# A change to a kernel

A Trainium2 kernel in raw Bass. Each change is traced through the code before it is run; then its result is given, and at the end why.

## The inputs

From the reference program:

~~~python
kernel_name = 'mk_seq_postln_d1_jaxref_r2_29f903'
_drawn_inputs = setup_inputs
def setup_inputs(seed: int=0):
    np.random.seed(seed)
    _w = jnp.asarray
    def _L0_attn_setup():
        import jax, jax.numpy as jnp
        import numpy as np
        B, S, D = (8, 2048, 512)
        H, DK, DV, L = (8, 64, 64, 128)
        key = jax.random.key(seed)
        ks = jax.random.split(key, 6)
        x = jax.random.normal(ks[0], (B, S, D), dtype=jnp.float32)
        sd = 1.0 / np.sqrt(D)
        Wq = jax.random.normal(ks[1], (D, H * DK), dtype=jnp.float32) * sd
        Wk = jax.random.normal(ks[2], (D, H * DK), dtype=jnp.float32) * sd
        Wv = jax.random.normal(ks[3], (D, H * DV), dtype=jnp.float32) * sd
        betas = jax.random.normal(ks[4], (1, H, 1, DV), dtype=jnp.float32)
        Wo = jax.random.normal(ks[5], (H * DV, D), dtype=jnp.float32) * (1.0 / np.sqrt(H * DV))
        return {'x': x, 'Wq': Wq, 'Wk': Wk, 'Wv': Wv, 'betas': betas, 'Wo': Wo}
    _L0_attn_in = _L0_attn_setup()
    def _L0_ffn_setup():
        import jax, jax.numpy as jnp
        import numpy as np
        EPS = 1e-05
        def _quantize(W):
            gamma = jnp.mean(jnp.abs(W))
            return jnp.clip(jnp.round(W / (gamma + EPS)), -1.0, 1.0)
        key = jax.random.key(seed)
        k_x, k_w1, k_b1, k_w2, k_b2 = jax.random.split(key, 5)
        n_embd = 512
        d_ff = 4 * n_embd
        B, S = (4, 2048)
        bound1 = 1.0 / np.sqrt(n_embd)
        bound2 = 1.0 / np.sqrt(d_ff)
        x = jax.random.normal(k_x, (B, S, n_embd), dtype=jnp.float32)
        W1 = jax.random.uniform(k_w1, (d_ff, n_embd), jnp.float32, -bound1, bound1)
        b1 = jax.random.uniform(k_b1, (d_ff,), jnp.float32, -bound1, bound1)
        W2 = jax.random.uniform(k_w2, (n_embd, d_ff), jnp.float32, -bound2, bound2)
        b2 = jax.random.uniform(k_b2, (n_embd,), jnp.float32, -bound2, bound2)
        return {'x': x, 'W1': W1, 'b1': b1, 'W2': W2, 'b2': b2}
    _L0_ffn_in = _L0_ffn_setup()
    _d = {'L0_attn_x': _L0_attn_in['x'], 'L0_attn_Wq': _L0_attn_in['Wq'], 'L0_attn_Wk': _L0_attn_in['Wk'], 'L0_attn_Wv': _L0_attn_in['Wv'], 'L0_attn_betas': _L0_attn_in['betas'], 'L0_attn_Wo': _L0_attn_in['Wo'], 'L0_ffn_W1': _L0_ffn_in['W1'], 'L0_ffn_b1': _L0_ffn_in['b1'], 'L0_ffn_W2': _L0_ffn_in['W2'], 'L0_ffn_b2': _L0_ffn_in['b2']}
    _x0 = _d['L0_attn_x']
    _d['L0_attn_x'] = jax.random.normal(jax.random.fold_in(jax.random.key(seed), 1), (8, 1024, 512), dtype=_x0.dtype)
    del _x0
    return _d
def setup_inputs(seed=0):
    import zlib
    import numpy as np
    out = dict(_drawn_inputs(seed))
    spreads = {}
    factors = {'L0_ffn_b1': 43.484, 'L0_ffn_b2': 64.0}
    for name, (base, spread) in spreads.items():
        noise = np.random.default_rng([zlib.crc32(name.encode()), seed]).standard_normal(out[name].shape)
        drawn = base * np.exp(spread * noise) if base else spread * noise
        out[name] = jnp.asarray(drawn.astype(out[name].dtype))
    for name, factor in factors.items():
        out[name] = (out[name] * factor).astype(out[name].dtype)
    return out
~~~

## The kernel

This version passes the check below. Parts that the changes do not touch are left out, as marked.

~~~python
from contextlib import ExitStack
import concourse.bass as bass
import concourse.mybir as mybir
ALU = mybir.AluOpType
ACT = mybir.ActivationFunctionType
F32 = mybir.dt.float32
F16 = mybir.dt.float16
BF16 = mybir.dt.bfloat16
U32 = mybir.dt.uint32
AX_X = mybir.AxisListType.X
AX_XY = mybir.AxisListType.XY
P = 128
EXPONENT = 0x7F800000
EPS = 1e-5
TG = 2
LIVE = 2
NX = 4
NH32 = 4
PIECES = 4
NBLOCKS = 32
SEMAPHORES = """
    ident half ident16 ones bload
    wmax wrow wchain wall wscale wsplit_hi wsplit thr_row thr_all thr_chain threshold wsum above below below_pool
    wturn wput bias_turn bias_col bias_max bias_row bias_cell bias_all hs_chain hscale gate_exp gate_chain gates
    amax amax_row amax_cell amax_all xscale sc0 sc1 sc2
# ... lines 26 to 32 stand in the diff
    B, S, D = x.shape
    H, DV = betas.shape[1], betas.shape[3]
    DK = Wq.shape[1] // H
    F = W1.shape[0]
    KT = D // P
    FT = F // P
    NPAIR = H * DK // P
    NSEG = S // P
    GT = TG * P
    NG = B // TG * NSEG
    DV1 = DV + 1
    assert DK == DV == 64 and D == 512 and H == 8 and B % (TG * LIVE) == 0 and S % P == 0
    ctx = ExitStack()
    with ctx:
        def sb(name, shape, dt=F32):
            return ctx.enter_context(nc.sbuf_tensor(name, shape, dt))
        sem = {n: ctx.enter_context(nc.semaphore("s_" + n)) for n in SEMAPHORES.split()}
        s_raw = [ctx.enter_context(nc.semaphore(f"s_raw{i}")) for i in range(8)]
# ... lines 51 to 56 stand in the diff
        w_hi = {n: sb(f"w{n}_hi", [P, KT, D], F16) for n in "kqvo"}
        w_lo = {n: sb(f"w{n}_lo", [P, KT, D], F16) for n in "kqvo"}
        w1t = sb("w1t", [P, KT, F], F16)
        w2t = sb("w2t", [P, FT, D], F16)
        arena = sb("arena", [P, 4, 2048], F32)
        ident32 = sb("ident32", [P, P])
        ident16 = sb("ident16", [P, P], F16)
        minus16 = sb("minus16", [P, P], F16)
# ... lines 65 to 73 left out
        rows = sb("rows", [P, NX, TG, D])
# ... lines 75 to 80 left out
        sq_t = sb("sq_t", [P, NPAIR, GT])
# ... lines 82 to 84 left out
        v_hi = sb("v_hi", [P, TG, D], F16)
        v_lo = sb("v_lo", [P, TG, D], F16)
        v1 = sb("v1", [P, TG, H, DV1])
        sk = sb("sk", [P, TG, H * DK])
        prob = sb("prob", [P, TG, H, P])
        pt_hi = sb("pt_hi", [P, TG, H, P], F16)
# ... lines 91 to 99 stand in the diff
        inv_sum = sb("inv_sum", [P, TG, H])
        dot_scale = sb("dot_scale", [P, TG, H])
        inv_den = sb("inv_den", [P, TG, H])
# ... lines 103 to 109 left out
        rstd = sb("rstd", [P, 2, TG])
        flat = arena[:].rearrange("p a b -> p (a b)")
# ... lines 112 to 121 stand in the diff
        W_AT = {n: i for i, n in enumerate("kqvo")}
        INV_W = {"k": 0, "q": 1, "v": 2, "o": 3}
# ... lines 124 to 131 left out
        (G_ALL, G_POW, G_INV, G_SCALE, G_Q, G_K, G_V, G_EXP, G_V11, G_RUN, G_AINV, G_ASCALE, G_WO) = range(13)
        def w(i):
            return ws[:, i:i + 1]
        def gcol(g, i):
            return gs[:, g, i:i + 1]
        W_ORDER = "kvqo"
        SUM_ORDER = [(1, 1), (1, 3), (1, 0), (1, 2), (2, 0), (2, 2), (2, 3), (2, 1)]
        def place(g):
            half, r = divmod(g, LIVE * NSEG)
            seg, live = divmod(r, LIVE)
            return half * LIVE * TG + live * TG, seg, live
        def by_t(g, t):
            return TG * g + t + 1
        def by_half(g, t, half):
            return 4 * g + 2 * t + half + 1
# ... lines 147 to 159 left out
        bank_of = {}
        block = ctx.enter_context(nc.Block())
        @block.tensor
        def _(pe):
            turn = [0]
            bank_free = {}
            def take(job):
                b = 2 + turn[0] % 4
                turn[0] += 1
                bank_of[job] = b
                if b in bank_free:
                    pe.wait_ge(*bank_free[b])
                return b
            def project_qk(g, n, j):
# ... lines 174 to 181 left out
                for c in range(2):
                    cols = slice((2 * j + c) * P, (2 * j + c + 1) * P)
# ... lines 184 to 202 left out
            def scores(g, t):
# ... lines 204 to 210 left out
                toks = slice(t * P, (t + 1) * P)
# ... lines 212 to 221 left out
            def turn_p(g, t, half):
# ... lines 223 to 230 left out
                bank_free[b] = (sem["pt"], by_half(g, t, half))
            def turn_sk(g, t):
                if g >= NG:
                    return
                b = take(("sk", g, t))
                pe.wait_ge(sem["elu"], 4 * g + 2)
                for c in range(NPAIR):
                    ins = pe.transpose(banks[b][:, c * P:(c + 1) * P], sk_t[:, c, t * P:(t + 1) * P], ident32[:])
                ins.then_inc(sem["skturn"], 1)
                bank_free[b] = (sem["skrow"], by_t(g, t))
            def read_memory(g, t):
# ... lines 242 to 260 stand in the diff
                b = take(("pv", g, t))
                ps = banks[b][:].rearrange("p (h v) -> p h v", h=H)
                pe.wait_ge(sem["pt"], by_half(g, t, 1))
                pe.wait_ge(sem["v"], by_t(g, t))
                for h in range(H):
                    cols = slice(h * DV, (h + 1) * DV)
                    at = h % 2 * NPAIR + h // 2
                    pe.matmul(ps[:, h], pt_hi[:, t, at], v_hi[:, t, cols], start=True, stop=False)
                    pe.matmul(ps[:, h], pt_hi[:, t, at], v_lo[:, t, cols], start=False, stop=False)
                    ins = pe.matmul(ps[:, h], pt_lo[:, t, at], v_hi[:, t, cols], start=False, stop=True)
                ins.then_inc(sem["pv"], 1)
                bank_free[b] = (sem["attd"], by_t(g, t))
# ... lines 273 to 323 stand in the diff
                n = 8 * g + j
                ps = banks[n % 2][:].rearrange("p (c t) -> p c t", c=2)
                if n < 2:
# ... lines 327 to 338 stand in the diff
                    return
                own = 6 + t
                toks = slice(t * P, (t + 1) * P)
                if piece == 0 and g:
                    pe.wait_ge(sem["res1"], by_t(g - 1, t))
                elif piece == 0:
# ... lines 345 to 389 left out
            def turn_w(n):
# ... lines 391 to 400 left out
                for j in range(4):
                    cols = slice(j * P, (j + 1) * P)
                    pe.matmul(ps[:, j], wabove[:, n % 2, cols], ident16[:], start=True, stop=False)
                    ins = pe.matmul(ps[:, j], wbelow[:, n % 2, cols], minus16[:], start=False, stop=True)
                ins.then_inc(sem["wturn"], 1)
# ... lines 406 to 437 left out
            turn_p(0, 1, 0)
# ... lines 439 to 445 stand in the diff
            turn_w(7)
# ... lines 447 to 456 left out
            for g in range(1, NG + 2):
                ffn_up(g - 2, 6)
# ... lines 459 to 465 stand in the diff
                    turn_w(20)
# ... lines 467 to 469 left out
                ffn_down(g - 2, 0, 1)
# ... lines 471 to 477 stand in the diff
                    turn_w(24)
# ... lines 479 to 491 left out
                ffn_down(g - 2, 1, 1)
# ... lines 493 to 499 stand in the diff
                ffn_down(g - 2, 1, 3)
# ... lines 501 to 510 left out
                turn_p(g, 1, 1)
# ... lines 512 to 518 stand in the diff
        def _(dve):
            def group_max(g):
                if g >= NG:
                    return
                dve.wait_ge(s_x[g % NX], 16 * (g // NX + 1))
                if g == 2:
                    dve.wait_ge(sem["amax_row"], 1)
                elif g > 2:
# ... lines 527 to 555 left out
            def scalars(g, level):
                if g >= NG:
                    return
                _, seg, _ = place(g)
# ... lines 560 to 586 left out
            def qk_split(g, n, j):
# ... lines 588 to 591 left out
                pairs = slice(2 * j, 2 * j + 2)
                count = 4 * g + 2 * (n == "q") + j + 1
                hi, lo = (q_hi, q_lo) if n == "q" else (k_hi, k_lo)
                dve.wait_ge(sem["kq_exp"], count)
                if g:
                    dve.wait_ge(sem["score"], by_t(g - 1, 1))
                dve.scalar_tensor_tensor(out=lo[:, pairs], in0=ps, scalar=2.0 ** -24, in1=hi[:, pairs], op0=ALU.mult,
# ... lines 599 to 605 stand in the diff
                dve.scalar_tensor_tensor(out=dst, in0=exp_tmp[:], scalar=1.0, in1=relu_tmp[:], op0=ALU.min,
                                         op1=ALU.add).then_inc(sem["elu"], 1)
            def v_split(g, t):
                if g >= NG:
                    return
                dve.wait_ge(sem["v1"], by_t(g, t))
                if g:
                    dve.wait_ge(sem["pv"], by_t(g - 1, t))
                dve.scalar_tensor_tensor(out=v_lo[:, t], in0=banks[bank_of["v", g, t]][:], scalar=2.0 ** -24, in1=v_hi[:, t],
                                         op0=ALU.mult, op1=ALU.subtract).then_inc(sem["v"], 1)
            def score_max(g, t, half):
# ... lines 617 to 619 left out
                hs = slice(4 * half, 4 * half + 4)
# ... lines 621 to 629 left out
            def p_split(g, t, half):
# ... lines 631 to 633 left out
                hs = slice(4 * half, 4 * half + 4)
                dve.wait_ge(sem["pt_hi"], by_half(g, t, half))
                dve.scalar_tensor_tensor(out=pt_lo[:, t, hs], in0=ps, scalar=2.0 ** 13, in1=pt_hi[:, t, hs], op0=ALU.mult,
                                         op1=ALU.subtract).then_inc(sem["pt"], 1)
            def invert_sums(g, t):
                if g >= NG:
                    return
                dve.wait_ge(sem["pexp"], by_half(g, t, 1))
                dve.reciprocal(inv_sum[:, t], row_sum[:, t]).then_inc(sem["invsum"], 1)
            def scale_sums(g, t):
# ... lines 644 to 646 left out
                dve.tensor_scalar(dot_scale[:, t], inv_sum[:, t], gcol(g, G_V11), None, ALU.mult).then_inc(sem["mix"], 1)
# ... lines 648 to 664 stand in the diff
                    return
                ps = banks[bank_of["pv", g, t]][:].rearrange("p (h v) -> p h v", h=H)
                dve.wait_ge(sem["mix"], by_t(g, t))
                if g:
                    dve.wait_ge(sem["mixed"], by_t(g - 1, t))
                dve.wait_ge(sem["pv"], by_t(g, t))
                dve.tensor_tensor(att_dot[:, t], ps, dot_scale[:, t].unsqueeze(2).to_broadcast([P, H, DV]),
                                  ALU.mult).then_inc(sem["attd"], 1)
            def mem_add(g, t):
# ... lines 674 to 705 stand in the diff
                r = rows[:, g % NX, t]
                if which == 0:
                    dve.wait_ge(sem["wo"], by_t(g, t))
                    ins = dve.scalar_tensor_tensor(out=r, in0=banks[bank_of["wo", g, t]][:], scalar=gcol(g, G_WO), in1=r,
                                                   op0=ALU.mult, op1=ALU.add)
                else:
                    dve.wait_ge(sem["yb"], by_t(g, t))
# ... lines 713 to 720 left out
            def normalise(g, t, which):
                if not 0 <= g < NG:
                    return
                r = rows[:, g % NX, t]
# ... lines 725 to 738 stand in the diff
                n = 8 * g + j
# ... lines 740 to 745 left out
                if j % 2 == 0:
                    dve.wait_ge(sem["h_hi"], n + 1)
                    dve.tensor_tensor(lo, h32[:, n % NH32], hi, ALU.subtract).then_inc(sem["h_dve"], 1)
# ... lines 749 to 751 left out
            def w_chain(n):
                at = W_ORDER.index(n)
# ... lines 754 to 762 left out
            def w_scale(n):
                at = W_ORDER.index(n)
# ... lines 765 to 768 left out
            def w_split(n, j):
                cols = slice(j * D // 2, (j + 1) * D // 2)
# ... lines 771 to 789 left out
                    dve.wait_ge(sem["wturn"], n - 1)
# ... lines 791 to 885 left out
            p_split(0, 1, 0)
# ... lines 887 to 893 stand in the diff
            x_lo(1, 0)
# ... lines 895 to 908 left out
            for g in range(1, NG + 2):
                h_split(g - 2, 6)
                mem_add(g - 1, 1)
# ... lines 912 to 918 stand in the diff
                    compare(22)
# ... lines 920 to 922 left out
                qk_split(g, "q", 0)
# ... lines 924 to 930 stand in the diff
                    compare(25)
# ... lines 932 to 946 left out
                if g == 1:
# ... lines 948 to 954 stand in the diff
                x_scale(g + 1, 3)
# ... lines 956 to 960 left out
                if (g + 1) % (LIVE * NSEG) < LIVE and LIVE * NSEG <= g + 1 < NG:
                    reset_memory((g + 1) // (LIVE * NSEG), place(g + 1)[2])
# ... lines 963 to 974 left out
                h_split(g - 1, 3)
# ... lines 976 to 982 stand in the diff
                normalise(g, 0, 0)
        @block.scalar
        def _(act):
            def x_hi(g, t):
# ... lines 987 to 991 left out
                act.activation(x_split[:, t, 0:D], rows[:, g % NX, t], ACT.Copy, scale=gcol(g, G_SCALE)).then_inc(sem["x_hi"], 1)
            def qk_split(g, n, j):
# ... lines 994 to 998 left out
                count = 4 * g + 2 * (n == "q") + j + 1
                dst = q_hi if n == "q" else k_hi
# ... lines 1001 to 1004 left out
                scale = gcol(g, G_Q if n == "q" else G_K)
                if g == 0:
                    act.wait_ge(sem["sc1"], 1)
                if count > 1:
                    act.wait_ge(sem["elu"], count - 1)
                act.activation(exp_tmp[:], banks[b][:], ACT.Exp, scale=scale)
                act.activation(relu_tmp[:], banks[b][:], ACT.Relu, scale=scale).then_inc(sem["kq_exp"], 1)
            def v_split(g, t):
                if g >= NG:
                    return
# ... lines 1015 to 1021 stand in the diff
                act.activation(v_hi[:, t], banks[b][:], ACT.Copy, scale=2.0 ** -24)
                act.activation(v1[:, t, :, 0:DV], banks[b][:].rearrange("p (h v) -> p h v", h=H), ACT.Copy,
                               scale=gcol(g, G_V)).then_inc(sem["v1"], 1)
            def exponentials(g, t, half):
                if g >= NG:
                    return
                ps = banks[bank_of["score", g, t, half]][:].rearrange("p (h t) -> p h t", h=4)
                if g:
                    act.wait_ge(sem["pturn"], by_half(g - 1, t, half))
                    act.wait_ge(sem["mix"], by_t(g - 1, t))
                act.wait_ge(sem["exp_bias"], by_half(g, t, half))
                for c in range(NPAIR):
                    at, h = NPAIR * half + c, 2 * c + half
# ... lines 1035 to 1037 left out
            def p_split(g, t, half):
                if g >= NG:
                    return
                ps = banks[bank_of["p", g, t, half]][:].rearrange("p (h t) -> p h t", h=4)
                if g:
                    act.wait_ge(sem["pv"], by_t(g - 1, t))
                act.wait_ge(sem["pturn"], by_half(g, t, half))
                act.activation(pt_hi[:, t, 4 * half:4 * half + 4], ps, ACT.Copy, scale=2.0 ** 13).then_inc(sem["pt_hi"], 1)
            def sk_copy(g, t):
# ... lines 1047 to 1074 stand in the diff
                n = 8 * g + j
                ps = banks[n % 2][:].rearrange("p (c t) -> p c t", c=2)
                if n == 0:
                    act.wait_ge(sem["hscale"], 1)
                    act.wait_ge(sem["wput"], NBLOCKS)
# ... lines 1080 to 1084 left out
                act.wait_ge(sem["ffn1"], n + 1)
# ... lines 1086 to 1090 left out
            def w_split(n, j):
                cols = slice(j * D // 2, (j + 1) * D // 2)
                act.wait_ge(sem["wscale"], W_ORDER.index(n) + 1)
                act.activation(w_hi[n][:, :, cols], raw[n][:, :, cols], ACT.Copy, scale=w(SCALE_W[n])).then_inc(sem["wsplit_hi"], 1)
            def w_sum(m, i):
                dst, src = unread, ffn_raw(m, i)
                if m == 2 and i >= 2:
                    dst, src = unread.rearrange("p (k f) -> p k f", k=KT), for_sum(i)
# ... lines 1099 to 1104 left out
            def put_w(n):
# ... lines 1106 to 1108 left out
                dst = w1t[:, :, f0:f0 + P] if m == 1 else w2t[:, b * 4:b * 4 + 4, i * P:(i + 1) * P]
                if n == 0:
                    act.wait_ge(sem["wsum"], 8)
                act.wait_ge(sem["wturn"], n + 1)
# ... lines 1113 to 1152 left out
            p_split(0, 1, 0)
# ... lines 1154 to 1160 stand in the diff
            for n in range(7, 12):
# ... lines 1162 to 1165 left out
            for g in range(1, NG + 2):
# ... lines 1167 to 1173 stand in the diff
                    put_w(21)
                qk_split(g, "q", 0)
# ... lines 1176 to 1182 stand in the diff
                    put_w(25)
# ... lines 1184 to 1193 left out
                if g == 1:
# ... lines 1195 to 1201 stand in the diff
                p_split(g, 0, 1)
# ... lines 1203 to 1207 left out
                p_split(g, 1, 1)
# ... lines 1209 to 1215 stand in the diff
        def _(pool):
            def fill_memory(half, live):
# ... lines 1218 to 1224 stand in the diff
                    return
                a = att_mem[:, t].rearrange("p h v -> p (h v)")
                b = att_dot[:, t].rearrange("p h v -> p (h v)")
                if first:
                    if g == 0 and t == 0:
                        pool.wait_ge(sem["gates"], 1)
                    pool.wait_ge(sem["attm"], by_half(g, t, 1))
                    pool.tensor_tensor(a, a, gate_in[:], ALU.mult).then_inc(sem["gated"], 1)
# ... lines 1233 to 1236 left out
                pool.tensor_tensor(a, a, b, ALU.add).then_inc(sem["mixed"], 1)
            def inverse_std(g, t, which):
                if not 0 <= g < NG:
                    return
                if g == 0 and t == 0 and which == 0:
                    pool.wait_ge(sem["half"], 2)
                pool.wait_ge(sem[f"mv{which}"], by_t(g, t))
                pool.tensor_scalar(var_eps[:, which, t:t + 1], mean_var[:, which, t, 1:2], EPS, None,
                                   ALU.add).then_inc(sem[f"var{which}"], 1)
# ... lines 1246 to 1248 left out
            def add_bias(g, t):
                if not 0 <= g < NG:
                    return
# ... lines 1252 to 1258 stand in the diff
                    return
# ... lines 1260 to 1263 left out
                pool.tensor_tensor(lo, h32[:, n % NH32], hi, ALU.subtract).then_inc(sem["h_pool"], 1)
# ... lines 1265 to 1271 left out
                    pool.wait_ge(sem["wturn"], n - 1)
                pool.tensor_scalar(wbelow[:, n % 2, :], src, w(BELOW[m]), None, ALU.is_lt).then_inc(sem["below_pool"], 1)
            pool.memset(ident32[:], 0.0).then_inc(sem["half"], 1)
            pool.wait_ge(sem["half"], 1)
            pool.affine_select(out=ident32[:], in_=ident32[:], compare_op=ALU.not_equal, fill=1.0, base=0, pattern=[[-1, P]],
                               channel_multiplier=1).then_inc(sem["ident"], 1)
            pool.memset(minus_half[:], -0.5).then_inc(sem["half"], 1)
# ... lines 1279 to 1323 left out
        def _(sp):
            def load_x(g):
                if g >= NG:
                    return
                b0, seg, _ = place(g)
# ... lines 1329 to 1340 left out
            def load_ffn_w(m, i):
                before = {(1, 2): "k", (1, 3): "q", (2, 0): "v", (2, 1): "o"}.get((m, i))
                if before:
                    sp.wait_ge(sem["wsplit"], 2 * W_ORDER.index(before) + 2)
                if m == 2 and i >= 2:
                    last = 4 * i + 3
                    sp.wait_ge(sem["above"], last + 1)
                    sp.wait_ge(sem["below"], last // 2 + 1)
                    sp.wait_ge(sem["below_pool"], last // 2 + 1)
                if m == 1:
                    src = W1.rearrange("(i f p) d -> i p f d", i=4, p=P)[i]
                    dst = ffn_raw(m, i).rearrange("p (f d) -> p f d", d=D)
                else:
# ... lines 1354 to 1364 stand in the diff
            def turn_x(g, t):
                if g >= NG:
                    return
                sp.wait_ge(sem["x_lo"], by_t(g, t))
# ... lines 1369 to 1374 stand in the diff
                b0, seg, _ = place(g)
                sp.wait_ge(sem["norm1"], by_t(g, t))
                sp.dma_start(out[b0 + t, seg * P:(seg + 1) * P, :], rows[:, g % NX, t]).then_inc(s_out[g % NX][t], 16)
# ... lines 1378 to 1380 left out
            sp.dma_start(gate_in[:], betas.rearrange("a h b v -> (a b) (h v)").rearrange("a n -> (a n)")
                         .partition_broadcast(P)).then_inc(sem["bload"], 16)
            sp.dma_start(b2_all[:], b2.partition_broadcast(P)).then_inc(sem["bload"], 16)
            sp.dma_start(b1_rows[:], b1.rearrange("(f p) -> f p", p=P)).then_inc(sem["bload"], 16)
# ... lines 1385 to 1392 left out
            load_x(2)
# ... lines 1394 to 1410 stand in the diff
                for t in range(TG):
                    sp.wait_ge(s_out[i][t], 16 * (NG // NX))
_INS = ["L0_attn_x", "L0_attn_Wq", "L0_attn_Wk", "L0_attn_Wv", "L0_attn_betas", "L0_attn_Wo",
        "L0_ffn_W1", "L0_ffn_b1", "L0_ffn_W2", "L0_ffn_b2"]
def kernel(**inputs):
# ... lines 1416 to 1420 left out
    for name in _INS:
        a = np.ascontiguousarray(inputs[name])
        arrays[f"in_{name}"] = a
        args.append(nc.dram_tensor(f"in_{name}", a.shape, mybir.dt.from_np(a.dtype), kind="ExternalInput").ap())
    shape = inputs["L0_attn_x"].shape
    args.append(nc.dram_tensor("out_rows", shape, F32, kind="ExternalOutput").ap())
# ... lines 1427 to 1429 left out
~~~

## The check

Each version is built for the chip and then run in the instruction-level simulator with its race detector on. The run must end, and the outputs must be finite and agree with the reference within bounds. A version can fail by a data race, a semaphore race, a deadlock, NaN or inf, wrong values, a read of memory that it has not written, or a refusal by the build. The simulator fills memory that was never written with NaN and refuses most reads of bytes that still belong to an earlier tile. The race detector takes semaphore waits and drains, with what follows from them, as order. Queue order serves between TensorE's matmuls and transposes, except in the row-tile case below; on another engine it does not order a compute instruction's write after an earlier compute instruction's read, whatever the distance. It also counts as data races, when nothing orders them, two engines on one PSUM bank and 32-partition quadrant, reads included; two matmuls from different row tiles of one tiling mode into one bank and quadrant; and two Pool instructions in which different Q7 cores both read or both write the same 16 partitions, the cores being counted from each operand's start partition. A wait on an engine's compute instruction covers its earlier compute instructions. Most reads of SBUF or PSUM bytes last written under another tensor's name are refused, padding included.

## Change 1, to the kernel above

~~~diff
--- before.py
+++ after.py
@@ -26,7 +26,7 @@
     x_hi x_lo kproj qproj kq_exp klo qlo elu vproj v_hi v1 v
     score rowmax exp_bias pexp pturn pt_hi pt skturn skrow
     reset_fill reset mem num den attm invsum mix pv attd gated mixed upd
-    aturn at_hi at wo res0 bn0 mv0 var0 rstd0 norm0 yturn yt_hi yt yb
+    a_hi a_lo wo res0 bn0 mv0 var0 rstd0 norm0 y_hi y_lo yb
     ffn1 relu h_hi h_dve h_pool ffn2 res1 bn1 mv1 var1 rstd1 norm1
 """
 def build_program(nc, x, Wq, Wk, Wv, betas, Wo, W1, b1, W2, b2, out):
@@ -51,6 +51,8 @@
         s_there = [ctx.enter_context(nc.semaphore(f"s_there{i}")) for i in range(2)]
         s_back = [ctx.enter_context(nc.semaphore(f"s_back{i}")) for i in range(2)]
         s_x = [ctx.enter_context(nc.semaphore(f"s_x{i}")) for i in range(NX)]
+        s_at = [ctx.enter_context(nc.semaphore(f"s_at{t}")) for t in range(TG)]
+        s_yt = [ctx.enter_context(nc.semaphore(f"s_yt{t}")) for t in range(TG)]
         s_xt = [ctx.enter_context(nc.semaphore(f"s_xt{t}")) for t in range(TG)]
         s_out = [[ctx.enter_context(nc.semaphore(f"s_out{i}_{t}")) for t in range(TG)] for i in range(NX)]
         banks = [ctx.enter_context(nc.psum_tensor(f"bank{i}", [P, 512], F32)) for i in range(8)]
@@ -91,9 +93,9 @@
         pt_lo = sb("pt_lo", [P, TG, H, P], F16)
         att_mem = sb("att_mem", [P, TG, H, DV])
         att_dot = sb("att_dot", [P, TG, H, DV])
-        at_hi = sb("at_hi", [P, TG, KT, P], F16)
-        at_lo = sb("at_lo", [P, TG, KT, P], F16)
-        mem = sb("mem", [P, LIVE * TG, NPAIR, 2 * DV1])
+        ay_split = sb("ay_split", [P, TG, 2 * D], F16)
+        at = sb("at", [P, TG, 2 * KT, P], F16)
+        mem = sb("mem", [P, LIVE * TG, NPAIR, DV1])
         row_max = sb("row_max", [P, TG, H])
         exp_bias = sb("exp_bias", [P, TG, H])
         row_sum = sb("row_sum", [P, TG, H])
@@ -112,10 +114,9 @@
         h_hi = flat[:, 0:2048].bitcast(F16).rearrange("p (f t) -> p f t", f=FT)
         h_lo = flat[:, 2048:4096].bitcast(F16).rearrange("p (f t) -> p f t", f=FT)
         h32 = flat[:, 4096:4096 + NH32 * 512].rearrange("p (b t) -> p b t", b=NH32)
-        yt_hi = sb("yt_hi", [P, 2, KT, GT], F16)
-        yt_lo = sb("yt_lo", [P, 2, KT, GT], F16)
-        wabove = yt_hi[:, 1].rearrange("p k t -> p (k t)").rearrange("p (b n) -> p b n", b=2)
-        wbelow = yt_lo[:, 1].rearrange("p k t -> p (k t)").rearrange("p (b n) -> p b n", b=2)
+        yt = sb("yt", [P, 2, TG, 2 * KT, P], F16)
+        wabove = yt[:, 1, 0].rearrange("p k t -> p (k t)").rearrange("p (b n) -> p b n", b=2)
+        wbelow = yt[:, 1, 1].rearrange("p k t -> p (k t)").rearrange("p (b n) -> p b n", b=2)
         unread = rows[:, NX - 1].rearrange("p t d -> p (t d)").bitcast(BF16)
         raw = {n: arena[:, i, :].rearrange("p (k n) -> p k n", k=KT) for i, n in enumerate("kqvo")}
         dram_w = {"k": Wk, "q": Wq, "v": Wv, "o": Wo}
@@ -242,19 +243,21 @@
                 if g >= NG:
                     return
                 _, seg, live = place(g)
-                for j in range(2):
-                    b = take(("read", g, t, j))
-                    ps = banks[b][:, 0:4 * DV1].rearrange("p (c n) -> p c n", c=2)
-                    pe.wait_ge(sem["elu"], 4 * g + 4)
-                    if seg:
-                        pe.wait_ge(sem["mem"], by_half(g - LIVE, t, 1))
-                    else:
-                        pe.wait_ge(sem["reset"], by_t(g // (LIVE * NSEG) * LIVE + live, t))
-                    for c in range(2):
-                        ins = pe.matmul(ps[:, c], sq_t[:, 2 * j + c, t * P:(t + 1) * P], mem[:, live * TG + t, 2 * j + c],
+                ps = []
+                for e in range(2):
+                    b = take(("read", g, t, e))
+                    ps.append(banks[b][:, 0:NPAIR * DV1].rearrange("p (c n) -> p c n", c=NPAIR))
+                    bank_free[b] = (sem["attm"], by_half(g, t, e))
+                pe.wait_ge(sem["elu"], 4 * g + 4)
+                if seg:
+                    pe.wait_ge(sem["mem"], by_t(g - LIVE, t))
+                else:
+                    pe.wait_ge(sem["reset"], by_t(g // (LIVE * NSEG) * LIVE + live, t))
+                for c in range(NPAIR):
+                    for e, own in enumerate((slice(0, DK), slice(DK, P))):
+                        ins = pe.matmul(ps[e][:, c], sq_t[own, c, t * P:(t + 1) * P], mem[own, live * TG + t, c],
                                         start=True, stop=True)
-                    ins.then_inc(sem["num"], 1)
-                    bank_free[b] = (sem["attm"], by_half(g, t, j))
+                ins.then_inc(sem["num"], 1)
             def attend(g, t):
                 if not 0 <= g < NG:
                     return
@@ -273,51 +276,29 @@
             def update_memory(g, t):
                 if not 0 <= g < NG:
                     return
-                vv = v1[:, t].rearrange("p (c e) n -> p c (e n)", e=2)
-                for j in range(2):
-                    b = take(("upd", g, t, j))
-                    ps = banks[b][:, 0:4 * DV1].rearrange("p (c n) -> p c n", c=2)
-                    pe.wait_ge(sem["skrow"], by_t(g, t))
-                    pe.wait_ge(sem["v1"], by_t(g, t))
-                    for c in range(2):
-                        ins = pe.matmul(ps[:, c], sk[:, t, (2 * j + c) * P:(2 * j + c + 1) * P], vv[:, 2 * j + c],
-                                        start=True, stop=True)
-                    ins.then_inc(sem["upd"], 1)
-                    bank_free[b] = (sem["mem"], by_half(g, t, j))
-            def turn_att(g, t):
-                if not 0 <= g < NG:
-                    return
-                b = take(("att", g, t))
-                ps = banks[b][:].rearrange("p (k c) -> p k c", k=KT)
-                a = att_mem[:, t].rearrange("p h v -> p (h v)")
-                pe.wait_ge(sem["mixed"], by_t(g, t))
-                for k in range(KT):
-                    ins = pe.transpose(ps[:, k], a[:, k * P:(k + 1) * P], ident32[:])
-                ins.then_inc(sem["aturn"], 1)
-                bank_free[b] = (sem["at"], by_t(g, t))
+                b = take(("upd", g, t))
+                ps = banks[b][:, 0:NPAIR * DV1].rearrange("p (c n) -> p c n", c=NPAIR)
+                pe.wait_ge(sem["skrow"], by_t(g, t))
+                pe.wait_ge(sem["v1"], by_t(g, t))
+                for c in range(NPAIR):
+                    for e, own in enumerate((slice(0, DK), slice(DK, P))):
+                        h = 2 * c + e
+                        ins = pe.matmul(ps[own, c], sk[:, t, h * DK:(h + 1) * DK], v1[:, t, h], start=True, stop=True)
+                ins.then_inc(sem["upd"], 1)
+                bank_free[b] = (sem["mem"], by_t(g, t))
             def project_out(g, t):
                 if not 0 <= g < NG:
                     return
                 b = take(("wo", g, t))
                 if g == 0 and t == 0:
                     pe.wait_ge(sem["wsplit"], 8)
-                pe.wait_ge(sem["at"], by_t(g, t))
+                pe.wait_ge(s_at[t], 16 * (g + 1))
                 for k in range(KT):
-                    pe.matmul(banks[b][:], at_hi[:, t, k], w_hi["o"][:, k, :], start=k == 0, stop=False)
-                    pe.matmul(banks[b][:], at_hi[:, t, k], w_lo["o"][:, k, :], start=False, stop=False)
-                    ins = pe.matmul(banks[b][:], at_lo[:, t, k], w_hi["o"][:, k, :], start=False, stop=k == KT - 1)
+                    pe.matmul(banks[b][:], at[:, t, k], w_hi["o"][:, k, :], start=k == 0, stop=False)
+                    pe.matmul(banks[b][:], at[:, t, k], w_lo["o"][:, k, :], start=False, stop=False)
+                    ins = pe.matmul(banks[b][:], at[:, t, KT + k], w_hi["o"][:, k, :], start=False, stop=k == KT - 1)
                 ins.then_inc(sem["wo"], 1)
                 bank_free[b] = (sem["res0"], by_t(g, t))
-            def turn_y(g, t):
-                if not 0 <= g < NG:
-                    return
-                b = take(("y", g, t))
-                ps = banks[b][:].rearrange("p (k c) -> p k c", k=KT)
-                pe.wait_ge(sem["norm0"], by_t(g, t))
-                for k in range(KT):
-                    ins = pe.transpose(ps[:, k], rows[:, g % NX, t, k * P:(k + 1) * P], ident32[:])
-                ins.then_inc(sem["yturn"], 1)
-                bank_free[b] = (sem["yt"], by_t(g, t))
             def ffn_up(g, j):
                 if not 0 <= g < NG:
                     return
@@ -327,12 +308,13 @@
                     pe.wait_ge(sem["wput"], NBLOCKS)
                 else:
                     pe.wait_ge(sem["relu"], n - 1)
-                pe.wait_ge(sem["yt"], by_t(g, 1))
+                for t in range(TG):
+                    pe.wait_ge(s_yt[t], 16 * (g + 1))
                 for c in range(2):
                     cols = slice((2 * j + c) * P, (2 * j + c + 1) * P)
                     for k in range(KT):
-                        pe.matmul(ps[:, c], w1t[:, k, cols], yt_hi[:, g % 2, k, :], start=k == 0, stop=False)
-                        ins = pe.matmul(ps[:, c], w1t[:, k, cols], yt_lo[:, g % 2, k, :], start=False, stop=k == KT - 1)
+                        pe.matmul(ps[:, c], w1t[:, k, cols], yt[:, g % 2, :, k], start=k == 0, stop=False)
+                        ins = pe.matmul(ps[:, c], w1t[:, k, cols], yt[:, g % 2, :, KT + k], start=False, stop=k == KT - 1)
                 ins.then_inc(sem["ffn1"], 1)
             def ffn_down(g, t, piece):
                 if not 0 <= g < NG:
@@ -439,7 +421,6 @@
             turn_w(3)
             turn_p(0, 1, 1)
             turn_w(4)
-            turn_att(0, 0)
             turn_w(5)
             update_memory(0, 0)
             turn_w(6)
@@ -459,7 +440,6 @@
                 update_memory(g - 1, 1)
                 project_qk(g, "k", 0)
                 ffn_up(g - 2, 7)
-                turn_y(g - 1, 0)
                 project_qk(g, "k", 1)
                 ffn_down(g - 2, 0, 0)
                 if g == 1:
@@ -471,7 +451,6 @@
                 if g == 1:
                     turn_w(22)
                     turn_w(23)
-                turn_att(g - 1, 1)
                 project_qk(g, "q", 1)
                 ffn_down(g - 2, 0, 2)
                 if g == 1:
@@ -493,7 +472,6 @@
                 if g == 1:
                     turn_w(30)
                     turn_w(31)
-                turn_y(g - 1, 1)
                 ffn_down(g - 2, 1, 2)
                 project_v(g, 1)
                 turn_p(g, 0, 0)
@@ -512,7 +490,6 @@
                 ffn_up(g - 1, 3)
                 update_memory(g, 0)
                 ffn_up(g - 1, 4)
-                turn_att(g, 0)
                 ffn_up(g - 1, 5)
                 project_out(g, 0)
         @block.vector
@@ -599,7 +576,7 @@
                                          op1=ALU.subtract).then_inc(sem[n + "lo"], 1)
                 if g:
                     if n == "q":
-                        dve.wait_ge(sem["num"], by_half(g - 1, 1, 1))
+                        dve.wait_ge(sem["num"], by_t(g - 1, 1))
                     else:
                         dve.wait_ge(sem["skturn"], by_t(g - 1, 1))
                 dst = (sq_t if n == "q" else sk_t)[:, pairs].rearrange("p c t -> p (c t)")
@@ -648,17 +625,17 @@
             def read_scale(g, t):
                 if g >= NG:
                     return
-                for j in range(2):
-                    ps = banks[bank_of["read", g, t, j]][:, 0:4 * DV1].rearrange("p (c n) -> p c n", c=2)
-                    heads = ps.rearrange("p c (e n) -> p (c e) n", e=2)
-                    hs = slice(4 * j, 4 * j + 4)
-                    dve.wait_ge(sem["num"], by_half(g, t, j))
-                    dve.reciprocal(inv_den[:, t, hs], heads[:, :, DV]).then_inc(sem["den"], 1)
-                    if g and j == 0:
-                        dve.wait_ge(sem["aturn"], by_t(g - 1, t))
-                    dve.wait_ge(sem["den"], by_half(g, t, j))
-                    dve.tensor_tensor(att_mem[:, t, hs], heads[:, :, 0:DV],
-                                      inv_den[:, t, hs].unsqueeze(2).to_broadcast([P, 4, DV]),
+                for e in range(2):
+                    ps = banks[bank_of["read", g, t, e]][:, 0:NPAIR * DV1].rearrange("p (c n) -> p c n", c=NPAIR)
+                    hs = slice(NPAIR * e, NPAIR * e + NPAIR)
+                    dst = att_mem[:, t].rearrange("p (c e) v -> p e c v", e=2)[:, e]
+                    if e == 0:
+                        dve.wait_ge(sem["num"], by_t(g, t))
+                    dve.reciprocal(inv_den[:, t, hs], ps[:, :, DV]).then_inc(sem["den"], 1)
+                    if g and e == 0:
+                        dve.wait_ge(sem["a_lo"], by_t(g - 1, t))
+                    dve.wait_ge(sem["den"], by_half(g, t, e))
+                    dve.tensor_tensor(dst, ps[:, :, 0:DV], inv_den[:, t, hs].unsqueeze(2).to_broadcast([P, NPAIR, DV]),
                                       ALU.mult).then_inc(sem["attm"], 1)
             def att_scale(g, t):
                 if not 0 <= g < NG:
@@ -674,32 +651,25 @@
                 if not 0 <= g < NG:
                     return
                 _, seg, live = place(g)
-                for j in range(2):
-                    ps = banks[bank_of["upd", g, t, j]][:, 0:4 * DV1].rearrange("p (c n) -> p c n", c=2)
-                    if j == 0:
-                        if seg:
-                            dve.wait_ge(sem["mem"], by_half(g - LIVE, t, 1))
-                        else:
-                            dve.wait_ge(sem["reset"], by_t(g // (LIVE * NSEG) * LIVE + live, t))
-                    dve.wait_ge(sem["upd"], by_half(g, t, j))
-                    for rs, cs in ((slice(0, DK), slice(0, DV1)), (slice(DK, P), slice(DV1, 2 * DV1))):
-                        m = mem[rs, live * TG + t, 2 * j:2 * j + 2, cs]
-                        ins = dve.tensor_tensor(m, ps[rs, :, cs], m, ALU.add)
-                    ins.then_inc(sem["mem"], 1)
+                m = mem[:, live * TG + t]
+                if seg:
+                    dve.wait_ge(sem["mem"], by_t(g - LIVE, t))
+                else:
+                    dve.wait_ge(sem["reset"], by_t(g // (LIVE * NSEG) * LIVE + live, t))
+                dve.wait_ge(sem["upd"], by_t(g, t))
+                dve.tensor_tensor(m, banks[bank_of["upd", g, t]][:, 0:NPAIR * DV1].rearrange("p (c n) -> p c n", c=NPAIR), m,
+                                  ALU.add).then_inc(sem["mem"], 1)
             def reset_memory(half, live):
                 for t in range(TG):
-                    count = by_t(half * LIVE + live, t)
-                    m = mem[:, live * TG + t]
-                    dve.wait_ge(sem["reset_fill"], count)
-                    dve.memset(m[0:DK, :, DV:DV1], 1.0 / DK)
-                    dve.memset(m[DK:P, :, 2 * DV1 - 1:2 * DV1], 1.0 / DK).then_inc(sem["reset"], 1)
-            def at_split(g, t):
-                if not 0 <= g < NG:
-                    return
-                ps = banks[bank_of["att", g, t]][:].rearrange("p (k c) -> p k c", k=KT)
-                dve.wait_ge(sem["at_hi"], by_t(g, t))
-                dve.scalar_tensor_tensor(out=at_lo[:, t], in0=ps, scalar=gcol(g, G_ASCALE), in1=at_hi[:, t], op0=ALU.mult,
-                                         op1=ALU.subtract).then_inc(sem["at"], 1)
+                    dve.wait_ge(sem["reset_fill"], by_t(half * LIVE + live, t))
+                    dve.memset(mem[:, live * TG + t, :, DV:DV1], 1.0 / DK).then_inc(sem["reset"], 1)
+            def a_lo(g, t):
+                if not 0 <= g < NG:
+                    return
+                dve.wait_ge(sem["a_hi"], by_t(g, t))
+                dve.scalar_tensor_tensor(out=ay_split[:, t, D:2 * D], in0=att_mem[:, t].rearrange("p h v -> p (h v)"),
+                                         scalar=gcol(g, G_ASCALE), in1=ay_split[:, t, 0:D], op0=ALU.mult,
+                                         op1=ALU.subtract).then_inc(sem["a_lo"], 1)
             def residual(g, t, which):
                 if not 0 <= g < NG:
                     return
@@ -725,14 +695,12 @@
                 dve.wait_ge(sem[f"rstd{which}"], by_t(g, t))
                 dve.tensor_scalar(r, r, mean_var[:, which, t, 0:1], rstd[:, which, t:t + 1], ALU.subtract,
                                   ALU.mult).then_inc(sem[f"norm{which}"], 1)
-            def y_split(g, t):
-                if not 0 <= g < NG:
-                    return
-                ps = banks[bank_of["y", g, t]][:].rearrange("p (k c) -> p k c", k=KT)
-                toks = slice(t * P, (t + 1) * P)
-                dve.wait_ge(sem["yt_hi"], by_t(g, t))
-                dve.scalar_tensor_tensor(out=yt_lo[:, g % 2, :, toks], in0=ps, scalar=2.0 ** 9, in1=yt_hi[:, g % 2, :, toks],
-                                         op0=ALU.mult, op1=ALU.subtract).then_inc(sem["yt"], 1)
+            def y_lo(g, t):
+                if not 0 <= g < NG:
+                    return
+                dve.wait_ge(sem["y_hi"], by_t(g, t))
+                dve.scalar_tensor_tensor(out=ay_split[:, t, D:2 * D], in0=rows[:, g % NX, t], scalar=2.0 ** 9,
+                                         in1=ay_split[:, t, 0:D], op0=ALU.mult, op1=ALU.subtract).then_inc(sem["y_lo"], 1)
             def h_split(g, j):
                 if not 0 <= g < NG:
                     return
@@ -887,7 +855,7 @@
             compare(4)
             p_split(0, 1, 1)
             compare(5)
-            at_split(0, 0)
+            a_lo(0, 0)
             mem_add(0, 0)
             compare(6)
             compare(7)
@@ -912,7 +880,7 @@
                 group_max(g + 1)
                 qk_split(g, "k", 0)
                 h_split(g - 2, 7)
-                y_split(g - 1, 0)
+                y_lo(g - 1, 0)
                 qk_split(g, "k", 1)
                 if g == 1:
                     compare(21)
@@ -924,7 +892,7 @@
                 if g == 1:
                     compare(23)
                     compare(24)
-                at_split(g - 1, 1)
+                a_lo(g - 1, 1)
                 x_scale(g + 1, 1)
                 qk_split(g, "q", 1)
                 if g == 1:
@@ -948,7 +916,7 @@
                     compare(31)
                 x_scale(g + 1, 2)
                 score_max(g, 1, 1)
-                y_split(g - 1, 1)
+                y_lo(g - 1, 1)
                 v_split(g, 1)
                 invert_sums(g, 0)
                 p_split(g, 0, 0)
@@ -976,7 +944,7 @@
                 mem_add(g, 0)
                 scalars(g + 1, 2)
                 h_split(g - 1, 4)
-                at_split(g, 0)
+                a_lo(g, 0)
                 x_lo(g + 1, 1)
                 h_split(g - 1, 5)
                 residual(g, 0, 0)
@@ -1015,7 +983,7 @@
                 b = bank_of["v", g, t]
                 if g:
                     act.wait_ge(sem["pv"], by_t(g - 1, t))
-                    act.wait_ge(sem["upd"], by_half(g - 1, t, 1))
+                    act.wait_ge(sem["upd"], by_t(g - 1, t))
                 else:
                     act.wait_ge(sem["ones"], 1)
                 act.wait_ge(sem["vproj"], by_t(g, t))
@@ -1047,28 +1015,24 @@
                 if g >= NG:
                     return
                 if g:
-                    act.wait_ge(sem["upd"], by_half(g - 1, t, 1))
+                    act.wait_ge(sem["upd"], by_t(g - 1, t))
                 act.wait_ge(sem["skturn"], by_t(g, t))
                 act.activation(sk[:, t], banks[bank_of["sk", g, t]][:], ACT.Copy).then_inc(sem["skrow"], 1)
-            def at_split(g, t):
-                if not 0 <= g < NG:
-                    return
-                ps = banks[bank_of["att", g, t]][:].rearrange("p (k c) -> p k c", k=KT)
+            def a_hi(g, t):
+                if not 0 <= g < NG:
+                    return
                 act.wait_ge(sem["sc2"], g + 1)
                 if g:
-                    act.wait_ge(sem["wo"], by_t(g - 1, t))
-                act.wait_ge(sem["aturn"], by_t(g, t))
-                act.activation(at_hi[:, t], ps, ACT.Copy, scale=gcol(g, G_ASCALE)).then_inc(sem["at_hi"], 1)
-            def y_split(g, t):
-                if not 0 <= g < NG:
-                    return
-                ps = banks[bank_of["y", g, t]][:].rearrange("p (k c) -> p k c", k=KT)
-                if g >= 2:
-                    act.wait_ge(sem["ffn1"], 8 * (g - 2) + 8)
-                elif g == 1:
-                    act.wait_ge(sem["wturn"], NBLOCKS)
-                act.wait_ge(sem["yturn"], by_t(g, t))
-                act.activation(yt_hi[:, g % 2, :, t * P:(t + 1) * P], ps, ACT.Copy, scale=2.0 ** 9).then_inc(sem["yt_hi"], 1)
+                    act.wait_ge(s_yt[t], 16 * g)
+                act.wait_ge(sem["mixed"], by_t(g, t))
+                act.activation(ay_split[:, t, 0:D], att_mem[:, t].rearrange("p h v -> p (h v)"), ACT.Copy,
+                               scale=gcol(g, G_ASCALE)).then_inc(sem["a_hi"], 1)
+            def y_hi(g, t):
+                if not 0 <= g < NG:
+                    return
+                act.wait_ge(s_at[t], 16 * (g + 1))
+                act.wait_ge(sem["norm0"], by_t(g, t))
+                act.activation(ay_split[:, t, 0:D], rows[:, g % NX, t], ACT.Copy, scale=2.0 ** 9).then_inc(sem["y_hi"], 1)
             def h_relu(g, j):
                 if not 0 <= g < NG:
                     return
@@ -1154,7 +1118,7 @@
             put_w(3)
             p_split(0, 1, 1)
             put_w(4)
-            at_split(0, 0)
+            a_hi(0, 0)
             put_w(5)
             put_w(6)
             x_hi(1, 0)
@@ -1167,7 +1131,7 @@
                 h_relu(g - 2, 6)
                 qk_split(g, "k", 0)
                 h_relu(g - 2, 7)
-                y_split(g - 1, 0)
+                y_hi(g - 1, 0)
                 qk_split(g, "k", 1)
                 if g == 1:
                     put_w(20)
@@ -1176,7 +1140,7 @@
                 if g == 1:
                     put_w(22)
                     put_w(23)
-                at_split(g - 1, 1)
+                a_hi(g - 1, 1)
                 qk_split(g, "q", 1)
                 if g == 1:
                     put_w(24)
@@ -1195,7 +1159,7 @@
                     put_w(30)
                     put_w(31)
                 exponentials(g, 1, 1)
-                y_split(g - 1, 1)
+                y_hi(g - 1, 1)
                 v_split(g, 1)
                 p_split(g, 0, 0)
                 sk_copy(g, 0)
@@ -1209,7 +1173,7 @@
                 x_hi(g + 1, 0)
                 h_relu(g - 1, 3)
                 h_relu(g - 1, 4)
-                at_split(g, 0)
+                a_hi(g, 0)
                 x_hi(g + 1, 1)
                 h_relu(g - 1, 5)
         @block.gpsimd
@@ -1218,7 +1182,7 @@
                 for t in range(TG):
                     if half:
                         last = half * LIVE * NSEG - LIVE + live
-                        pool.wait_ge(sem["mem"], by_half(last, t, 1))
+                        pool.wait_ge(sem["mem"], by_t(last, t))
                     pool.memset(mem[:, live * TG + t], 0.0).then_inc(sem["reset_fill"], 1)
             def gate_mix(g, t, first):
                 if not 0 <= g < NG:
@@ -1252,7 +1216,7 @@
                 r = rows[:, g % NX, t]
                 if g == 0 and t == 0:
                     pool.wait_ge(sem["bload"], 48)
-                pool.wait_ge(sem["yturn"], by_t(g, t))
+                pool.wait_ge(sem["y_lo"], by_t(g, t))
                 pool.tensor_tensor(r, r, b2_all[:], ALU.add).then_inc(sem["yb"], 1)
             def h_rest(g, j):
                 if not 0 <= g < NG:
@@ -1354,11 +1318,14 @@
                     src = W2.rearrange("(i p) f -> i p f", p=P)[i]
                     dst = ffn_raw(m, i)
                 sp.dma_start(dst, src).then_inc(ffn_raw_loaded(m, i)[0], 16)
-            def bounce(g):
+            def bounce_out(g):
                 if g >= NG:
                     return
                 sp.wait_ge(sem["amax"], g + 1)
                 sp.dma_start(amax_dram[g], amax[:, g % 2]).then_inc(s_there[g % 2], 16)
+            def bounce_back(g):
+                if g >= NG:
+                    return
                 sp.wait_ge(s_there[g % 2], 16 * ((g + 1) // 2))
                 sp.wait_ge(sem["amax_all"], g)
                 sp.dma_start(amax_row[:], amax_dram[g].partition_broadcast(P)).then_inc(s_back[g % 2], 16)
@@ -1369,6 +1336,22 @@
                 if g:
                     sp.wait_ge(sem["vproj"], by_t(g - 1, t))
                 sp.dma_start_transpose(xt[:, t], x_split[:, t]).then_inc(s_xt[t], 16)
+            def turn_att(g, t):
+                if not 0 <= g < NG:
+                    return
+                sp.wait_ge(sem["a_lo"], by_t(g, t))
+                if g:
+                    sp.wait_ge(sem["wo"], by_t(g - 1, t))
+                sp.dma_start_transpose(at[:, t], ay_split[:, t]).then_inc(s_at[t], 16)
+            def turn_y(g, t):
+                if not 0 <= g < NG:
+                    return
+                if g >= 2:
+                    sp.wait_ge(sem["ffn1"], 8 * (g - 2) + 8)
+                elif g == 1:
+                    sp.wait_ge(sem["wturn"], NBLOCKS)
+                sp.wait_ge(sem["y_lo"], by_t(g, t))
+                sp.dma_start_transpose(yt[:, g % 2, t], ay_split[:, t]).then_inc(s_yt[t], 16)
             def put_out(g, t):
                 if not 0 <= g < NG:
                     return
@@ -1394,17 +1377,24 @@
             load_ffn_w(1, 2)
             load_ffn_w(2, 0)
             load_ffn_w(1, 3)
-            bounce(1)
+            bounce_out(1)
+            bounce_back(1)
             load_ffn_w(2, 1)
+            turn_att(0, 0)
+            turn_x(1, 0)
             load_ffn_w(2, 2)
+            turn_x(1, 1)
             load_ffn_w(2, 3)
-            turn_x(1, 0)
-            turn_x(1, 1)
             for g in range(1, NG + 2):
-                bounce(g + 1)
+                turn_y(g - 1, 0)
+                bounce_out(g + 1)
+                bounce_back(g + 1)
+                turn_att(g - 1, 1)
                 put_out(g - 2, 0)
+                turn_y(g - 1, 1)
                 put_out(g - 2, 1)
                 turn_x(g + 1, 0)
+                turn_att(g, 0)
                 turn_x(g + 1, 1)
                 load_x(g + 2)
             for i in range(NX):
~~~

### Trace

1. Hunks in order.
- SEMAPHORES: aturn, at_hi, at, yturn, yt_hi, yt go; a_hi, a_lo, y_hi, y_lo come.
- New s_at[2], s_yt[2].
- Buffers: at_hi/at_lo become ay_split and `at`; mem loses half its last axis; yt_hi/yt_lo become yt, with wabove/wbelow re-aliased.
- PE: read_memory uses 64-row operands and two banks; update_memory uses one bank and 64-partition outputs; turn_att and turn_y go; project_out and ffn_up wait on DMA semaphores.
- DVE: the num wait, read_scale, mem_add, reset_memory, a_lo, y_lo.
- ACT: upd waits, a_hi, y_hi.
- Pool: mem wait, add_bias wait.
- SP: bounce split in two, turn_att and turn_y added, prologue and loop reordered.

2. Space and semaphores. at_hi+at_lo were 4096 bytes per partition; `at` is 2*8*128*2 = 4096. ay_split adds 2*1024*2 = 4096. mem goes from 4*4*130*4 = 8320 to 4160. yt is 8192, as before. The net is -64 bytes. Semaphores: 99 named plus 8+2+2+4+2+2+2+8 = 30 makes 129, under the 256 on the core, of which some are reserved.

3. read_memory. Can two row tiles meet in one bank? `ps[e][:, c]` puts rows 0-63 in the first bank and rows 64-127 in the second. Both operands use `own`, so their start partitions agree. The output is [128, 65] in a 260-column region. Each matmul is its own group in disjoint columns, so a cleared has_written bit costs nothing. The next user of either bank waits for attm at by_half(g,t,e), after completion of the old writes. No shared bank arises.

4. Head mapping. sq_t pair c holds head 2c on partitions 0-63 and 2c+1 on 64-127. mem[own, slot, c] is that head's 64x65 block. read_scale writes `"p (c e) v -> p e c v"`[:, e], head 2c+e: c=3, e=1 gives head 7. inv_den is indexed 4e+c, and both lines use the same hs. The shapes are [P,4,64] throughout. The values match the old block-diagonal read.

5. update_memory. The output `ps[own, c]` has M=64 at start partition 0 or 64, with K=128: two column tiles in one bank. The Trainium skill's PSUM page says different column tiles may access one bank at once, and only different row tiles may not. first_mm clears only the written quadrants, here 0-1 or 2-3, and nothing accumulates. v1[:, t, h] is [128, 65]. All 128 partitions x 4 x 65 are written before mem_add reads them. mem_add takes one PSUM and one SBUF input, which is legal.

6. Counts of num, mem and upd. Each is now one per (g,t), so by_t = 2g+t+1. The PE order is (0,0), (0,1), (1,0), ... Waits: qk_split num by_t(g-1,1); ACT v_split and sk_copy upd by_t(g-1,t); fill_memory mem by_t(last,t); read_memory by_t(g-LIVE,t). For g=2, t=0 the value is 1, which is mem_add(0,0). No half count remains on these names in the printed lines. den and attm stay at two per (g,t), matching by_half.

7. reset_memory. Pool zeroes the slot; DVE waits reset_fill and sets column DV to 1/64 on all partitions, which is the two old columns merged. reset still rises once per t.

8. att_mem reuse. read_scale(g,t) waits a_lo by_t(g-1,t); a_lo waited a_hi, and a_hi waited mixed. All three readers and writers are covered. gate_mix waits attm by_half(g,t,1), after both strided writes.

9. ay_split reuse. a_hi(g,t) waits `s_yt[t], 16*g`, meaning turn_y(g-1,t) has landed; a_lo follows a_hi. y_hi(g,t) waits `s_at[t], 16*(g+1)`, so the attention half has been transposed, and y_lo follows y_hi. Each DMA waits for its lo half, which implies the hi half. Could two DMAs share one count? turn_y(g,t) needs y_lo, y_hi, s_at, a_lo, a_hi and then s_yt at 16g, so one is in flight at a time. For s_at the wait on wo(g-1,t) does the same.

10. Destinations. turn_att waits wo by_t(g-1,t), the last reader of at[:, t]. turn_y for g>=2 waits ffn1 at 8*(g-2)+8, every ffn_up of g-2. For g==1 it waits wturn 32, the last reader of wabove/wbelow, which alias yt[:,1]; g=0 writes yt[:,0]. The aliases share the tensor name yt and hold 1024 elements each, viewed as 2x512.

11. Transpose form. Source [128,1024] f16, destination [128,8,128]: 2-byte, in SBUF, issued from SP, in the form turn_x uses. Block k is hi and KT+k is lo, as the matmuls read. All transposes are on SP, so there is one stream. The 32-byte start of `at` and yt depends on the allocator and on left-out buffers; it cannot be settled here. ffn_up's rhs yt[:, g%2, :, k] is [128,2,128] for 256 output columns in token order t, c.

12. rows. y_lo reads rows after y_hi waited norm0; add_bias waits y_lo, which implies y_hi's read is done. The in-place add is ordered after both.

13. SP prologue, is there a cycle? turn_att(0,0) needs a_lo(0,0), after compare(5). Those need W1 data and sums loaded earlier; for_sum loads are not in the reordered part. turn_x(1,0) needs x_lo(1,0), after compare(7). load (2,2) needs above 12; load (2,3) needs 16. W2 i=2 serves compare(24) onward, which comes in g=1. project_out(0,0) gets s_at without any later SP item.

14. SP loop, middle trip g=5. turn_y(4,0) needs y_lo(4,0), after group_max(6) (x loaded in trip 4) and qk_split(5,k,0) (xt turned in trip 4). bounce_out(6) then has its amax; bounce_back(6) needs amax_all of group 5. x_scale(6,...) before a_lo(4,1) on DVE therefore has its data, since bounce_back precedes turn_att(4,1). put_out(3,0) stands before turn_y(4,1): does norm1(3,0) need ffn_up(4,0)? It needs ffn_down(3,0,3), which PE issues before those ffn_up calls; its exact DVE place is left out. put_out(3,1) comes after turn_y(4,1), so even h_split(4,3) ahead of it would be served. turn_x(6,0), turn_att(5,0), turn_x(6,1) follow the DVE order a_lo(5,0), x_lo(6,1). project_out(5,0) ends PE's trip after them.

15. Last trips. At g=NG, turn_y(NG-1,0), turn_att(NG-1,1) and turn_y(NG-1,1) run and turn_att(NG,0) returns. At NG+1 only put_out remains.

16. Bank rotation. Fewer takes make the occupant four takes back older. read_memory's second take now waits before the first bank's matmuls, but read_scale needed both halves before, so an occupant released after it would already have hung. No new cycle is seen.

17. Weighing. No fault was found. The riskiest new access is the shared ay_split, closed by `act.wait_ge(s_at[t], 16 * (g + 1))` and `act.wait_ge(s_yt[t], 16 * g)`. What remains is an SP queue cycle through left-out DVE lines and the transpose alignment. The forecast is a pass.

Verdict before the run: it passes the check (chance of passing: 80 in 100).

### Result

The version passed the check.

## Why change 1 passed

A near version deadlocked:

~~~text
DeadlockException: Deadlock detected!
simulate(): machine quiescent with 9 timeline(s) still parked — deadlock:
  Core 0: DVE waits for PE, PE waits for DVE.
  Core 0: DVE is stuck at I-19676 (TensorScalarPtr, kernel.py:583): s_num (Sem165) is 2 and must be >= 4. PE I-1045 (Matmult, kernel.py:258) would add 1, but comes 243 instructions after I-769, where PE is stuck; 61 more instructions would add to it.
  Core 0: PE is stuck at I-769 (EventSemaphore, just before kernel.py:385): s_above (Sem117) is 23 and must be >= 24. DVE I-19678 (TensorScalarPtr, kernel.py:760) would add 1, but comes 1 instruction after I-19676, where DVE is stuck; 8 more instructions would add to it.
[cut]
~~~

From that version to this one:

~~~diff
--- before.py
+++ after.py
@@ -577,5 +577,5 @@
                 if g:
                     if n == "q":
-                        dve.wait_ge(sem["num"], by_half(g - 1, 1, 1))
+                        dve.wait_ge(sem["num"], by_t(g - 1, 1))
                     else:
                         dve.wait_ge(sem["skturn"], by_t(g - 1, 1))
@@ -657,5 +657,4 @@
                 else:
                     dve.wait_ge(sem["reset"], by_t(g // (LIVE * NSEG) * LIVE + live, t))
-                dve.wait_ge(sem["num"], by_t(g, t))
                 dve.wait_ge(sem["upd"], by_t(g, t))
                 dve.tensor_tensor(m, banks[bank_of["upd", g, t]][:, 0:NPAIR * DV1].rearrange("p (c n) -> p c n", c=NPAIR), m,
@@ -985,5 +984,5 @@
                 if g:
                     act.wait_ge(sem["pv"], by_t(g - 1, t))
-                    act.wait_ge(sem["upd"], by_half(g - 1, t, 1))
+                    act.wait_ge(sem["upd"], by_t(g - 1, t))
                 else:
                     act.wait_ge(sem["ones"], 1)
@@ -1017,5 +1016,5 @@
                     return
                 if g:
-                    act.wait_ge(sem["upd"], by_half(g - 1, t, 1))
+                    act.wait_ge(sem["upd"], by_t(g - 1, t))
                 act.wait_ge(sem["skturn"], by_t(g, t))
                 act.activation(sk[:, t], banks[bank_of["sk", g, t]][:], ACT.Copy).then_inc(sem["skrow"], 1)
~~~

The easiest place to break is the change from two increments of `num` per (g,t) to one, since every wait on it must be recounted. `read_memory` now ends in a single `ins.then_inc(sem["num"], 1)`, and the passing wait is `dve.wait_ge(sem["num"], by_t(g - 1, 1))`. At g=1 this asks for 2, exactly what group 0 gives.

The near version kept `by_half(g - 1, 1, 1)` = 4*0+2*1+1+1 = 4. The message shows it: `s_num` "is 2 and must be >= 4". PE's next increment, I-1045, lies behind I-769. There PE waits for `above` to reach 24, and DVE can raise it only at I-19678, just after the stuck I-19676. That closes the cycle. The rule comes from the code's counts and the message.

The near version also kept `by_half(g - 1, t, 1)` on `upd` in ACT. At g=1, t=1, `v_split` would need 4 while group 0 gives 2, and `update_memory(1, 1)` itself needs that `v1`; likely a second hang (not run).

The near version's extra `num` wait in `mem_add` was not the cause: `upd` is a later PE increment where `read_memory` is issued first, an order that partly rests on left-out lines.

The trace in hindsight. The forecast was right. Step 6 decided it: it recounted `num`, `mem` and `upd` at one per (g,t) and found no half count left in the printed waits, exactly what the near version got wrong. The trace never asked what orders `mem_add`'s write of `mem` after `read_memory`'s read; the `upd` wait likely does. Steps 13, 14 and 16 rest partly on left-out lines, and step 16's bank argument is loose. The pass settles, for the build and simulator, the SP queue order, the bank rotation and the transpose start left open in step 11. It settles nothing about alignment on a chip.

To carry over. When a change merges two increments of a semaphore into one, recount every wait on that semaphore on every engine, and compare the first trip's demand with what the producer has given by then.
